# A change to a kernel

A Trainium2 kernel in raw Bass. Each change is traced through the code before it is run; then its result is given, and at the end why.

## The inputs

From the reference program:

~~~python
kernel_name = 'mk_decoder_preln_d2_seqx_r8_c795b5'
~~~

The reference program's inputs, by name, type and shape:

~~~text
x: float32 [4, 256, 256]
ctx_512: float32 [4, 512, 64]
L0_attn_q1_w: float32 [256, 256]
L0_attn_k1_w: float32 [256, 256]
L0_attn_q2_w: float32 [256, 256]
L0_attn_k2_w: float32 [256, 256]
L0_attn_v_w: float32 [256, 256]
L0_attn_o_w: float32 [256, 256]
L0_attn_lambda_param: float32 [16]
L0_xattn_Wq: float32 [2048, 256]
L0_xattn_w_kc_q: float32 [16, 128, 192]
L0_xattn_w_kc_kv: float32 [16, 128, 64]
L0_xattn_W_qr: float32 [16, 192, 64]
L0_xattn_W_kr: float32 [16, 64, 64]
L0_xattn_Wo: float32 [256, 2048]
L0_ffn_gate_weight: float32 [64, 256]
L0_ffn_inv_mapping: int32 [8, 8]
L0_ffn_mask_up_W: float32 [8, 256, 8]
L0_ffn_gate_W: float32 [8, 176, 256]
L0_ffn_gate_qa: float32 [8, 8, 8, 256]
L0_ffn_gate_qb: float32 [8, 8, 176, 8]
L0_ffn_gate_scale: float32 [8, 176]
L0_ffn_up_W: float32 [8, 176, 256]
L0_ffn_up_qa: float32 [8, 8, 8, 256]
L0_ffn_up_qb: float32 [8, 8, 176, 8]
L0_ffn_up_scale: float32 [8, 176]
L0_ffn_down_W: float32 [8, 256, 176]
L0_ffn_down_qa: float32 [8, 8, 8, 176]
L0_ffn_down_qb: float32 [8, 8, 256, 8]
L0_ffn_down_scale: float32 [8, 256]
L0_ffn_sh_gate_W: float32 [352, 256]
L0_ffn_sh_up_W: float32 [352, 256]
L0_ffn_sh_down_W: float32 [256, 352]
L1_attn_W_in: float32 [1024, 256]
L1_attn_conv_w: float32 [512, 1, 4]
L1_attn_conv_b: float32 [512]
L1_attn_W_out: float32 [256, 512]
L1_attn_W_mlp1: float32 [1024, 256]
L1_attn_W_mlp2: float32 [256, 1024]
L1_xattn_Wq: float32 [2048, 256]
L1_xattn_w_kc_q: float32 [16, 128, 192]
L1_xattn_w_kc_kv: float32 [16, 128, 64]
L1_xattn_W_qr: float32 [16, 192, 64]
L1_xattn_W_kr: float32 [16, 64, 64]
L1_xattn_Wo: float32 [256, 2048]
L1_ffn_w_gate: float32 [704, 256]
L1_ffn_w_up: float32 [704, 256]
L1_ffn_w_down: float32 [256, 704]
L1_ffn_up_reorder_index: int32 [256]
L1_ffn_down_reorder_index: int32 [704]
~~~

## The kernel

This version passes the check below. Parts that the changes do not touch are left out, as marked.

~~~python
from contextlib import ExitStack
import concourse.bass as bass
from concourse import mybir
P = 128
NB, S, D = 4, 256, 256
T = NB * S
TB = S // P
NT = T // P
KD = D // P
H = 16
HD = D // H
LC = 512
LT = LC // P
DC, DCQ, R, KH = 64, 192, 64, 128
# ... lines 15 to 18 left out
FI = 704
FC = (FI + P - 1) // P
FH = FI // 2
# ... lines 22 to 69 left out
def schedule():
    ev = []
    add = lambda *e: ev.append(e)
    n = NB * H
    def folds(layer, c, part):
# ... lines 75 to 78 left out
        elif part == 2 and layer == 0:
            add("fold_z", c)
        elif part in (1, 2):
            add("fold_y", c, part - 1)
        elif part == 3:
            add("fold_u", layer, c)
    add("norm", "A", 0)
    add("scale", "A", 0)
# ... lines 87 to 89 left out
    for i in range(n + 6):
        b, at = divmod(i, H)
# ... lines 92 to 99 left out
        if 1 <= i <= n:
            add("a_inverse", i - 1)
            add("a_scale", i - 1)
# ... lines 103 to 107 left out
        if i >= 21 and (i - 21) % H == 0:
            add("scale", "B", (i - 21) // H)
        if b + 1 < NB:
            if at == 2:
                add("norm", "A", b + 1)
            elif at == 3:
                add("scale", "A", b + 1)
            elif at == 5:
                add("xt", "A", b + 1)
            elif at == 10:
# ... lines 118 to 122 left out
        if i < NB:
            add("rope", i)
# ... lines 125 to 127 left out
    def at(unit, *events):
        forward.setdefault(unit, []).extend(events)
    def quantised(units, b):
        for k, e in zip(units, [("f_quant", b, part) for part in range(4)] + [("f_xt", b), ("f_sel", b)]):
            at(k, e)
    def tile(m, base, gates, ups, rest):
        for x in range(2):
            at(base + gates[x], ("f_g", m, x))
            at(base + ups[x], ("f_u", m, x))
        names = ("f_silu", "f_product", "f_scale", "f_rescale", "f_exponent", "f_sum", "f_round", "f_t", "f_y", "f_add")
# ... lines 138 to 148 left out
    tile(5, 63, *paired, (1,))
    last = NB - 1
    at(62, ("f_quant", last, 0, 0))
    at(63, ("f_quant", last, 1, 0))
    at(64, ("f_quant", last, 2, 0), ("f_quant", last, 3, 0))
# ... lines 154 to 167 stand in the diff
        if L == 0:
            add("xt", "B", 0)
            add("kv_turn", L, 0)
            for p in range(ahead):
                add("x_q", *divmod(p, H // 2))
        for i in range(n + 8):
            if i % H == 4 and i // H + 1 < NB:
                add("xt", "BE"[L], i // H + 1)
            if i < n:
                add("x_scores", L, i)
            if 3 <= i < n + 3:
                add("x_turn", L, i - 3, 0)
                add("x_turn", L, i - 3, 1)
            if i < n:
                add("x_exp", L, i)
            if 1 <= i <= n:
                add("x_norm", L, i - 1)
            if i >= 6 and i % 2 == 0 and i - 6 < (n, n - H)[L]:
                add("x_heads", L, (i - 6) // 2)
            if L == 1 and n - H <= i - 4 < n:
                add("x_heads", L, *placed(L, i - 4))
            p = i // 2 + ahead
            b, g = divmod(p, H // 2)
            if L == 0 and i % 2 == 1 and p < n // 2:
                add("x_q", b, g)
            if L == 1 and i % 2 == 1 and p <= n // 2:
# ... lines 194 to 196 left out
            if L == 1 and i % 2 == 0 and ahead < p <= n // 2:
                add("r_g", *divmod(p - 1, H // 2), 1)
            whole = (NB, NB - 1)[L]
            if i >= 21 and (i - 21) % H == 0 and (i - 21) // H < whole:
                add("x_out", L, (i - 21) // H, 0)
# ... lines 202 to 215 stand in the diff
                for e in gating((i - 22) // H).get((i - 22) % H, ()):
                    add(*e)
            if L == 1:
                for e in forward.pop(i, ()):
                    add(*e)
# ... lines 221 to 224 left out
    last = [e for es in gating(NB - 1).values() for e in es]
    shared = [("m_sg", 0), ("m_su", 0), ("m_sg", 1), ("m_su", 1), ("m_sy", 0), ("m_sg", 2), ("m_su", 2), ("m_sy", 1),
              ("m_sg", 3), ("m_su", 3), ("m_sy", 2), ("m_sy", 3)]
    after = {1: last[0:1], 2: last[1:2], 3: last[2:4], 5: last[4:5], 6: last[5:7], 9: last[7:8]}
# ... lines 229 to 233 left out
    both = lambda kind, b: [("norm", kind, b), ("scale", kind, b)]
    inner = {30: both("D", 0) + both("G", 0), 31: [("xt", "G", 0), ("d_x", 0)],
             32: [("d_conv", 0, 0), ("d_z", 0), ("norm", "D", 1), ("d_conv", 0, 1), ("scale", "D", 1),
                  ("norm", "G", 1), ("d_conv", 0, 2), ("scale", "G", 1)],
             33: [("xt", "G", 1), ("d_x", 1), ("d_conv", 0, 3), ("d_silu", 0)],
             34: [("d_gate", 0), ("d_conv", 1, 0), ("d_z", 1), ("norm", "D", 2), ("d_conv", 1, 1), ("scale", "D", 2),
                  ("norm", "G", 2), ("d_conv", 1, 2), ("scale", "G", 2)],
             35: [("d_out", 0), ("xt", "G", 2), ("d_x", 2), ("norm", "H", 0), ("d_conv", 1, 3), ("scale", "H", 0),
                  ("d_silu", 1)],
             36: [("d_z", 2), ("norm", "D", 3), ("d_conv", 2, 0), ("scale", "D", 3), ("norm", "G", 3),
                  ("d_conv", 2, 1), ("scale", "G", 3), ("d_gate", 1)]}
    prepare = {i: [] for i in range(len(m) + 5)}
    prepare[0].append(("w_start",))
    prepare[0].append(("w_table",))
    prepare[1].append(("w_count",))
    for what, first in ((0, 0), (1, 2), (2, 4), (3, 11)):
        for c in range(FC):
            prepare[first + c // 3].append(("w_fetch", what, c))
    rest = [("w_dmax",), ("w_dall",)] + [("w_quant", 2, p) for p in range(4)]
    for k, e in enumerate(rest):
        prepare[5 + k].append(e)
    for a in range(2):
        rest = [("w_quant", a, p) for p in range(6)] + [("w_turn", a), ("w_gather", a, 0), ("w_gather", a, 1),
# ... lines 257 to 277 left out
    rest = [("xt", "H", 0), ("d_m1", 0, 0), ("d_m1", 0, 1),
            ("d_out", 1), ("norm", "H", 1), ("d_conv", 2, 2), ("scale", "H", 1), ("d_conv", 2, 3),
            ("xt", "G", 3), ("d_x", 3), ("d_silu", 2), ("d_m2", 0), ("norm", "E", 0), ("d_conv", 3, 0), ("scale", "E", 0),
            ("d_z", 3), ("d_conv", 3, 1), ("d_gate", 2), ("d_conv", 3, 2),
            ("xt", "H", 1), ("d_m1", 1, 0), ("d_conv", 3, 3), ("d_silu", 3), ("d_m1", 1, 1),
            ("d_out", 2), ("norm", "H", 2), ("scale", "H", 2), ("fold", 0, 0), ("fold", 0, 1), ("d_gate", 3),
            ("d_m2", 1), ("norm", "E", 1), ("scale", "E", 1), ("xt", "H", 2), ("d_m1", 2, 0), ("d_m1", 2, 1),
            ("d_out", 3), ("norm", "H", 3), ("scale", "H", 3), ("fold", 0, 2), ("xt", "E", 0), ("kv_turn", 1, 0),
            ("fold", 0, 3), ("d_m2", 2), ("norm", "E", 2), ("r_g", 0, 0, 0), ("scale", "E", 2), ("fold", 1, 0),
# ... lines 287 to 289 left out
            ("scale", "E", 3), ("fold", 2, 1), ("r_g", 0, 3, 1), ("fold", 2, 2), ("fold", 2, 3),
# ... lines 291 to 320 left out
def decoder(nc, d, out):
# ... lines 322 to 325 left out
    last, attention = [{}, {}], True
# ... lines 327 to 343 left out
    norm_no = {e[1:]: n for n, e in enumerate(e for e in steps if e[0] == "norm")}
# ... lines 345 to 347 left out
    with ExitStack() as ctx:
        def sb(name, shape, dt=F32):
            return ctx.enter_context(nc.sbuf_tensor(name, shape, dt))
        def sem(name):
            return ctx.enter_context(nc.semaphore(name))
        X = sb("X", [P, NT, D])
        XN = sb("XN", [P, NT, D])
# ... lines 355 to 357 left out
        stats = sb("stats", [P, 2, TB, 6])
        mv = sb("mv", [P, 2, TB, 2])
        rstd = sb("rstd", [P, 2, 2, TB])
# ... lines 361 to 365 left out
        def halfwords(e, *dims):
            tensor, start = area(slot_of[e])
            return carve_as(psum[tensor], start, BF16, *dims)
# ... lines 369 to 402 left out
        L = carve(fold, 5632, 4, DC)
# ... lines 404 to 426 left out
        w_mask = sb("w_mask", [P, D])[:, :]
# ... lines 428 to 437 left out
        f_X = carve(flat_staged, o, 2, TB, D); o += 1024
# ... lines 439 to 444 left out
        f_TQ = carve_as(flat_staged, o, BF16, 2, FI); o += FI
        f_TT = carve_as(flat_staged, o, BF16, 2, FC, P); o += FC * P
        f_Y = carve(flat_staged, o, 2, D); o += 512
        f_T = [carve(work, at, FI) for at in (16896, 17600, 18304)]
        f_E = [carve(work, at, FI) for at in (19008, 19712, 14848)]
        f_s = sb("f_s", [P, 2, 3, NT])
# ... lines 451 to 466 left out
        m_sc = carve(work, o, NT, NX + 2); o += 528
        m_rep = carve(work, o, NT, NX + 2); o += 528
        m_wd = carve(work, o, NT, NX); o += 512
        o = 16896
        m_wdT = carve(work, o, T, rows=NX); o += 1024
        m_flat = carve(work, o, NT, NX); o += 512
        m_val = carve(work, o, NT, NX); o += 512
        m_ex = carve(work, o, NT, NX); o += 512
        m_w = carve(work, o, NT, NX); o += 512
        m_t8 = carve(work, o, NT, 8); o += 64
        m_mx = carve(work, o, NT, NE); o += 64
        m_sum = carve(work, o, NT, NE); o += 64
        m_rsum = carve(work, o, NT, NE); o += 64
        m_nm = carve(work, o, NT); o += 8
        m_rs = carve(work, o, NT); o += 8
        m_r = carve(work, o, NT); o += 8
# ... lines 483 to 489 left out
        m_scal = carve(work, o, NT, NE); o += 64
# ... lines 491 to 512 left out
        norm_stats = sem("norm_stats")
        norm_rstd = sem("norm_rstd")
        normed = sem("normed")
# ... lines 516 to 536 left out
        w_quantised = sem("w_quantised")
        f_xq_ready = sem("f_xq_ready")
        f_silu = sem("f_silu")
        f_product = sem("f_product")
        f_inverse = sem("f_inverse")
        f_scaled = sem("f_scaled")
# ... lines 543 to 549 stand in the diff
        expert_loaded = [sem(f"expert_loaded{f}") for f in range(NE)]
        expert_scaled = sem("expert_scaled")
        m_sel_ready = sem("m_sel_ready")
        m_max_ready = sem("m_max_ready")
        m_wd_ready = sem("m_wd_ready")
        m_val_ready = sem("m_val_ready")
# ... lines 556 to 564 left out
        def full(eng, e):
            eng.wait_ge(slot_full[slot_of[e]], use_of[e] + 1)
        def free(ins, e):
            ins.then_inc(slot_free[slot_of[e]], 1)
        def taken(eng, e):
            eng.wait_ge(slot_free[slot_of[e]], use_of[e] + 1)
# ... lines 571 to 587 left out
        def _(sp):
            sp.dma_start(X[:, 0:TB, :], d["x"][0].rearrange("(t p) d -> p t d", p=P)).then_inc(x_loaded[0], 16)
# ... lines 590 to 592 left out
            sp.dma_start(X[:, TB:2 * TB, :], d["x"][1].rearrange("(t p) d -> p t d", p=P)).then_inc(x_loaded[1], 16)
# ... lines 594 to 597 left out
            for b in range(2, NB):
                sp.dma_start(X[:, TB * b:TB * b + TB, :], d["x"][b].rearrange("(t p) d -> p t d", p=P))\
# ... lines 600 to 640 left out
                    sp.dma_start(r_cos, d["r_cos"]).then_inc(r_tables, 16)
                    sp.dma_start(r_sin, d["r_sin"]).then_inc(r_tables, 16)
            for b in range(NB - 1):
                sp.wait_ge(x_done, TB * (b + 1))
                sp.dma_start(out[b].rearrange("(t p) d -> p t d", p=P), X[:, TB * b:TB * b + TB, :])\
# ... lines 646 to 652 stand in the diff
        def _(pool):
            pool.memset(neg_half[:, :], -0.5).then_inc(half_set, 1)
            pool.memset(a_V, 0.0).then_inc(a_v_zeroed, 1)
            pool.wait_ge(half_set, 1)
            steps_done = [0]
            def norm(e):
                _, kind, b, *t = e
                n = norm_no[e[1:]]
                ts = slice(t[0], t[0] + 1) if t else slice(0, TB)
                pool.wait_ge(norm_stats, n + 1)
                if kind in "GH":
                    ins = pool.tensor_scalar(rstd[:, n % 2, 0, :], mv[:, n % 2, :, 1], 1e-24, 1.0 / D,
                                             ALU.max, ALU.mult)
                else:
                    ins = pool.tensor_scalar(rstd[:, n % 2, 0, ts], mv[:, n % 2, ts, 1], EPS, None, ALU.add)
# ... lines 668 to 670 left out
                pool.tensor_tensor(rstd[:, n % 2, 1, ts], rstd[:, n % 2, 0, ts], neg_half[:, ts], ALU.pow)\
                    .then_inc(norm_rstd, 1)
            def rope(e):
# ... lines 674 to 692 left out
            def w_start(e):
                full(pool, ("m_wt", NB - 1))
                for a in range(2):
                    pool.memset(w_W[:, a, FC - 1, :], 0.0).then_inc(w_zeroed, 1)
            def w_fetch(e):
                _, what, c = e
                n = min(P, FI - c * P)
# ... lines 700 to 704 left out
                elif what == 1:
# ... lines 706 to 709 left out
                else:
                    a, name = ((0, "f_gate"), (1, "f_up"))[what - 2]
                    pool.wait_ge(w_chained, 16 * FC)
                    if what == 3 and c == 0:
                        pool.wait_ge(w_quantised, 1)
                        pool.memset(w_W[:, 0, FC - 1, :], 0.0).then_inc(w_zeroed, 1)
# ... lines 716 to 719 left out
            def w_dall(e):
                pool.wait_ge(w_dmax_ready, 1)
                pool.partition_all_reduce(w_drow, w_tmp[:, 0, :], P, RMAX).then_inc(w_dall_ready, 1)
            def f_product_(e):
                n = e[1]
                if n >= TB * (NB - 1):
                    return
                for x in range(2):
                    taken(pool, ("f_u", n, x))
                pool.wait_ge(f_silu, n + 1)
# ... lines 730 to 741 stand in the diff
                i = e[1]
                pool.wait_ge(a_inverted, i + 1)
                if i >= 4:
                    full(pool, ("a_turn", i - 4))
# ... lines 746 to 752 stand in the diff
                if e[0] in tail:
                    tail[e[0]](e)
                if e[0] == "d_gate":
                    b = e[1]
                    pool.wait_ge(d_silu_ready, b + 1)
# ... lines 758 to 768 left out
        def _(act):
# ... lines 770 to 772 left out
            def xt(e):
                b = e[2]
                full(act, e)
                free(act.activation(XT[:, :, b * S:(b + 1) * S], view(e, KD, S), ACT.Copy), e)
            def a_q(e):
# ... lines 778 to 780 left out
                for m in range(2):
                    ins = act.activation(a_QM[:, e[1] % 2, m, :], view(e, S), ACT.Copy, scale=qmask[:, m:m + 1])
                free(ins, e)
            def a_v(e):
# ... lines 785 to 787 left out
                for t in range(TB):
                    dst = a_V[:, b % 2, t, :].rearrange("p (h c) -> p h c", c=32)[:, :, 0:HD]
                    src = view(e, TB, H, HD)[:, t]
                    ins = act.activation(dst, src, ACT.Copy)
# ... lines 792 to 803 left out
            def a_turn(e):
                p, t = divmod(e[1], 2)
                full(act, e)
                free(act.activation(a_AT[:, 2 * p % 8:2 * p % 8 + 2, :, t * P:(t + 1) * P], view(e, 2, TB, P),
                                    ACT.Copy), e)
            def copy_to(dst, *dims, **kw):
                def f(e):
                    full(act, e)
                    free(act.activation(dst(e), view(e, *dims, **kw), ACT.Copy), e)
                return f
            def kv_turn(e):
                _, lay, b = e
                full(act, e)
                for t in range(2):
                    for half in range(2):
                        ins = act.activation(kv_keys(b, half, t), kv_slot(e, t), ACT.Copy)
                free(ins, e)
            def x_q(e):
# ... lines 822 to 824 left out
                free(act.activation(x_Q[lay][(H // 2 * b + g) % PAIRS[lay]], view(e, S), ACT.Copy), e)
# ... lines 826 to 867 left out
            def m_wx(e):
# ... lines 869 to 872 left out
                free(act.activation(m_WX[:, f % 3, :], view(e, T), ACT.Copy), e)
# ... lines 874 to 882 left out
            def d_x(e):
# ... lines 884 to 890 left out
                free(act.activation(d_XP[:, b % 2, :, TAPS - 1:XPAD], view(e, DI // P, S), ACT.Copy), e)
# ... lines 892 to 907 left out
            def fold_n(e):
# ... lines 909 to 911 left out
                free(act.activation(N[0:rows, 4 * c:4 * c + 4], view(e, 4, 2, DC, rows=rows), ACT.Copy), e)
            def fold_y(e):
# ... lines 914 to 916 left out
                for h in range(2):
                    src = view(e, 2, 512)[:, h, 0:KD * DCQ].rearrange("p (k q) -> p k q", k=KD)
                    act.activation(Y[:, :, g, 2 * h, :], src[:, :, 0:P], ACT.Copy)
                    for x in range(2):
                        at = 64 * x + 32 * h
                        ins = act.activation(Y[:, :, g, 1, at:at + 32], src[:, :, P + 32 * x:P + 32 * x + 32],
                                             ACT.Copy)
                free(ins, e)
            def w_turn(e):
                full(act, e)
                src = halfwords(e, KD, FC * P)[:, :, 0:FI]
                free(act.activation(w_QT, src, ACT.Copy), e)
            def w_gather(e):
                _, a, k = e
                full(act, e)
                src = view(e, 2, 512)[:, :, 0:FH]
                free(act.activation(w_in[a][:, k, :].rearrange("p (a b) -> p a b", a=2), src, ACT.Copy), e)
            def f_xt(e):
                full(act, e)
                at = columns(e)
                src = halfwords(e, KD, S)[:, :, at]
                free(act.activation(f_XT[:, e[1] % 2, :, at], src, ACT.Copy), e)
            def f_sel(e):
                full(act, e)
                at = columns(e)
                free(act.activation(f_XS[:, e[1] % 2, :, at], view(e, KD, S)[:, :, at], ACT.Copy), e)
            def f_silu_(e):
                n = e[1]
                for x in range(2):
                    taken(act, ("f_g", n, x))
                if n >= 2:
                    act.wait_ge(f_product, n - 1)
# ... lines 949 to 954 stand in the diff
                _, lay, i = e
                if lay == 1:
                    act.wait_ge(x_inverted, i + 1)
                    for a in range(2):
                        ins = act.activation(x_P[:, i % 3, a, :], x_P[:, i % 3, a, :], ACT.Copy,
                                             scale=x_r[:, i % 4, a:a + 1])
                    ins.then_inc(x_norm_ready, 1)
            def f_t(e):
# ... lines 963 to 968 stand in the diff
            todo = {"xt": xt, "a_q": a_q, "a_v": a_v, "a_exp": a_exp, "a_turn": a_turn,
                    "kv_turn": kv_turn, "x_q": x_q, "r_q": x_q,
                    "fold_n": fold_n,
                    "fold_l": copy_to(lambda e: L, 4, DC),
                    "fold_z": copy_to(lambda e: Z[:, :, 4 * DC * e[1]:4 * DC * (e[1] + 1)], KD, 4 * DC),
# ... lines 974 to 977 left out
                    "w_row": copy_to(lambda e: w_rows[e[1]], FI),
                    "f_xt": f_xt, "f_sel": f_sel,
                    "f_silu": f_silu_, "f_rescale": f_rescale, "f_t": f_t, "x_norm": x_norm,
# ... lines 981 to 983 left out
            for e in steps:
                if e[0] in todo:
                    todo[e[0]](e)
        @block.vector
        def _(dve):
            chain, tap = [0], {}
            def link(ins):
                chain[0] += 1
                ins.then_inc(dve_step, 1)
                dve.wait_ge(dve_step, chain[0])
            def norm(e):
                _, kind, b, *one = e
                n = norm_no[e[1:]]
                tiles = one or range(TB)
                if kind in "GH":
                    if kind == "G":
                        dve.wait_ge(normed, TB * (norm_no[("D", b)] + 1))
                    for t in range(TB):
                        src = XN[:, TB * b + t, :]
                        ins = dve.scalar_tensor_tensor(out=d_J, in0=src, scalar=1.0, in1=src, op0=ALU.mult,
                                                       op1=ALU.mult, accum_out=mv[:, n % 2, t, 1:2])
                        if t == TB - 1:
                            ins.then_inc(norm_stats, 1)
                        else:
                            link(ins)
                    return
                if kind == "A":
# ... lines 1011 to 1018 stand in the diff
                dve.wait_ge(norm_rstd, n + 1)
                if kind in "GH":
                    g = gh_no[(kind, b)]
                    if g >= 2:
                        full(dve, ("xt", *gh[g - 2]))
                    for t in range(TB):
                        dve.tensor_scalar(d_N[:, TB * (g % 2) + t, :], XN[:, TB * b + t, :],
                                          rstd[:, n % 2, 1, t:t + 1], None, ALU.mult).then_inc(normed, 1)
                    return
                for t in one or range(TB):
                    dve.tensor_scalar(XN[:, TB * b + t, :], X[:, TB * b + t, :], mv[:, n % 2, t, 0:1],
                                      rstd[:, n % 2, 1, t:t + 1], ALU.subtract, ALU.mult)\
                        .then_inc(normed, 1)
# ... lines 1032 to 1037 left out
            def x_out(e):
                _, lay, b, t = e
                full(dve, e)
                x = X[:, TB * b + t, :]
                free(dve.tensor_tensor(x, view(e, D), x, ALU.add), e)
                taken(dve, e)
            def a_scores(e):
                i = e[1]
                full(dve, e)
                dve.tensor_reduce(a_nm[:, i % 4, :], view(e, 4, S), AX.X, ALU.max, negate=True)\
# ... lines 1048 to 1067 left out
            def residual(e):
                b = e[-1]
                full(dve, e)
                xb = X[:, TB * b:TB * b + TB, :]
# ... lines 1072 to 1074 left out
            def x_scores(e):
                i = e[2]
                full(dve, e)
                dve.tensor_reduce(x_nm[:, i % 4, :], view(e, 2, LC), AX.X, ALU.max, negate=True)\
# ... lines 1079 to 1096 left out
            def m_gate(e):
                b = e[1]
                ts = slice(TB * b, TB * b + TB)
# ... lines 1100 to 1104 left out
                dve.tensor_reduce(m_nm[:, ts], view(e, TB, NX), AX.X, ALU.max, negate=True).then_inc(m_max_ready, 1)
            def m_top(e):
                _, b, t = e
                ts, n = slice(TB * b, TB * b + TB), TB * b + t
# ... lines 1109 to 1125 left out
            def m_flat_(e):
                b = e[1]
                ts = slice(TB * b, TB * b + TB)
# ... lines 1129 to 1137 left out
            def m_soft(e):
                b = e[1]
                ts = slice(TB * b, TB * b + TB)
# ... lines 1141 to 1258 left out
            def to_fp8(v, e, q):
                exponents(v, e)
                link(dve.tensor_tensor(v, v, e, ALU.add))
                return dve.tensor_tensor(q, v, e, ALU.subtract)
            def w_table(e):
# ... lines 1264 to 1275 left out
            def w_count(e):
                full(dve, e)
                free(dve.tensor_scalar(w_mask, view(e, D), 0.0, None, ALU.is_gt), e)
                taken(dve, e)
            def w_dmax(e):
                dve.wait_ge(w_fetched[2], 16 * FC)
                dve.wait_ge(w_zeroed, 2)
                dve.tensor_reduce(w_tmp[:, 0, :], w_W[:, 0].rearrange("p c o -> p o c"), AX.X, ALU.max,
                                  apply_absolute_value=True).then_inc(w_dmax_ready, 1)
            def w_scaled(a, part):
                w = w_W[:, 1 if a == 0 else 0]
                if a == 2:
# ... lines 1288 to 1290 left out
                    link(dve.tensor_tensor(w, w, w_tmp[:, 1:2, :].to_broadcast([P, FC, D]),
                                           ALU.mult))
                elif part == 0:
                    dve.wait_ge(w_fetched[a], 16 * FC)
                    if a == 1:
                        dve.wait_ge(w_zeroed, 3)
                    link(dve.tensor_tensor(w, w,
                                           w_mask.unsqueeze(1).to_broadcast([P, FC, D]), ALU.mult))
                elif part == 1:
                    link(dve.tensor_reduce(w_max[:, 0, :], w, AX.X, ALU.max, apply_absolute_value=True))
# ... lines 1301 to 1303 left out
                    link(over_range(w_max, 0, FC, w_max[:, 0, :]))
                else:
                    for c in range(FC):
                        link(dve.tensor_scalar(w[:, c, :], w[:, c, :], w_max[:, 2, c:c + 1], None,
                                               ALU.mult))
            def w_quant(e):
                _, a, part = e
                w = w_W[:, 1 if a == 0 else 0]
                first = 1 if a == 2 else 3
                if part < first:
                    w_scaled(a, part)
                elif part == first:
                    exponents(w, w_tmp)
                elif part == first + 1:
                    link(dve.tensor_tensor(w, w, w_tmp, ALU.add))
                else:
                    dve.tensor_tensor(w_down if a == 2 else w_Q, w, w_tmp, ALU.subtract)\
                        .then_inc(w_quantised, 1)
            def f_quant(e):
                _, b, part, *one = e
# ... lines 1324 to 1342 stand in the diff
                    if b >= 2 and tiles[0] == 0:
                        full(dve, ("f_xt", b - 2))
                    link(dve.tensor_tensor(v, v, x, ALU.add))
                    dve.tensor_tensor(f_XQ[:, b % 2, ts], v, x, ALU.subtract).then_inc(f_xq_ready, 1)
            def dequantise(e, a, dst):
# ... lines 1348 to 1350 left out
                free(dve.scalar_tensor_tensor(out=dst[:, at], in0=view(e, FH), scalar=f_s[:, 0, 1, n:n + 1],
                                              in1=w_rows[a][:, at], op0=ALU.mult, op1=ALU.mult), e)
            def f_g(e):
# ... lines 1354 to 1357 left out
                if n >= 2:
                    dve.wait_ge(f_silu, n - 1)
                dequantise(e, 0, f_G[:, n % 2, :])
            def f_u(e):
                dequantise(e, 1, f_T[e[1] % 3])
            def f_scale(e):
                n = e[1]
                dve.wait_ge(f_product, n + 1)
                link(dve.tensor_reduce(f_s[:, 1, 0, n:n + 1], f_T[n % 3], AX.X, ALU.max,
                                       apply_absolute_value=True))
                over_range(f_s[:, 1], n, 1, f_s[:, 1, 0, n:n + 1]).then_inc(f_inverse, 1)
            def f_product_(e):
                n = e[1]
                if n >= TB * (NB - 1):
                    for x in range(2):
                        taken(dve, ("f_u", n, x))
                    dve.wait_ge(f_silu, n + 1)
# ... lines 1375 to 1383 stand in the diff
                link(dve.tensor_scalar(f_E[n % 3].bitcast(I32), f_T[n % 3].bitcast(I32), EXPONENT, None,
# ... lines 1385 to 1396 stand in the diff
                if n >= 2:
# ... lines 1398 to 1404 stand in the diff
                    "m_a2": m_a2, "m_y": m_y, "m_sy": residual,
                    "norm": norm, "scale": scale, "a_k": a_k, "a_heads": a_heads, "a_scores": a_scores, "a_inverse": a_inverse, "a_mix": a_mix,
                    "a_out": residual,
                    "x_scores": x_scores, "x_norm": x_norm, "x_heads": x_heads, "x_out": x_out}
            for e in steps:
                if e[0] in todo:
                    todo[e[0]](e)
        @block.tensor
        def _(pe):
# ... lines 1414 to 1417 left out
            def xt(e):
                _, kind, b = e
                if xt_no[(kind, b)] == 0:
                    pe.wait_ge(ident_loaded, 16)
                pe.wait_ge(normed, TB * (norm_no[(kind, b)] + 1))
                o = view(e, KD, TB, P)
                for t in range(TB):
                    for k in range(KD):
                        if kind in "GH":
                            src = d_N[:, TB * (gh_no[kind, b] % 2) + t, k * P:(k + 1) * P]
                        else:
                            src = XN[:, TB * b + t, k * P:(k + 1) * P]
                        ins = pe.transpose(o[:, k, t, :], src, ident[:, :])
# ... lines 1431 to 1433 left out
            def a_in(w):
                def f(e):
# ... lines 1436 to 1439 left out
                    elif g == 0:
# ... lines 1441 to 1632 left out
            def part(f, at, *dims, **kw):
# ... lines 1634 to 1750 left out
            def w_count(e):
                pe.wait_ge(w_tables, 1)
                return group(view(e, D), [(ones16, w_hit[:, k, :]) for k in range(KD)])
            def w_turn(e):
                a = e[1]
                pe.wait_ge(w_quantised, a + 2)
                o = halfwords(e, KD, FC * P)
                for c in range(FC):
                    n = min(P, FI - c * P)
# ... lines 1760 to 1770 left out
            def w_row(e):
                for c in range(FC):
                    n = min(P, FI - c * P)
                    ins = pe.matmul(view(e, FI)[:, c * P:c * P + n], w_max[0:n, 1, c:c + 1].to_broadcast([n, P]),
                                    ident[0:n, 0:n], start=True, stop=True)
                return ins
            def f_xt(e):
                _, b, *one = e
                pe.wait_ge(f_xq_ready, b + 1 + (one[0] if one else 0))
                o = halfwords(e, KD, S)
                for t in one or range(TB):
# ... lines 1782 to 1785 left out
            def f_sel(e):
                b = e[1]
                taken(pe, ("f_xt", *e[1:]))
# ... lines 1789 to 1793 left out
            def hidden(e):
                name, n, x = e
                a = 0 if name == "f_g" else 1
                b, t = divmod(n, TB)
                taken(pe, ("f_sel", b, t) if b == NB - 1 else ("f_sel", b))
                taken(pe, ("w_gather", a, 1))
                return group(view(e, FH), [(f_XS[:, b % 2, k, t * P:(t + 1) * P], w_in[a][:, k, x * FH:(x + 1) * FH])
# ... lines 1801 to 1807 stand in the diff
                    ins = pe.transpose(o[0:m, c, :], f_TQ[:, n % 2, c * P:c * P + m], ident16)
                return ins
# ... lines 1810 to 1815 stand in the diff
                    pairs.append((f_TT[0:m, n % 2, c, :], w_down[0:m, c, :]))
                return group(view(e, D), pairs)
            todo = {"w_count": w_count, "w_turn": w_turn, "w_gather": w_gather, "w_row": w_row, "f_xt": f_xt,
                    "f_sel": f_sel, "f_g": hidden, "f_u": hidden, "f_t": f_t, "f_y": f_y,
                    "d_x": d_x, "d_z": wide_in(d_win, lambda e: 4), "d_out": d_out, "d_m1": d_m1, "d_m2": d_m2,
# ... lines 1821 to 1828 left out
            for e in steps:
                if e[0] in PE_STEPS:
# ... lines 1831 to 1835 left out
                    todo[e[0]](e).then_inc(slot_full[s], 1)
def host_layout(i):
# ... lines 1838 to 1857 left out
    def rope(length, dim):
# ... lines 1859 to 1864 left out
    cos, sin = rope(LC, DC)
    a["k_cos"], a["k_sin"] = (w.reshape(LT, P, DC).transpose(1, 0, 2) for w in (cos, sin))
    cos, sin = rope(S, DCQ)
    main = np.r_[0:64, QH:QH + 64]
    rest = [np.r_[64:QH], np.r_[QH + 64:DCQ]]
    both = np.concatenate([rest[0], rest[0], rest[1], rest[1]])
    a["r_cos"], a["r_sin"] = (np.stack([w.T[main], w.T[both]], axis=1) for w in (cos, sin))
    chunks = np.zeros((8, P, CHUNK), np.float32)
    for lay in range(2):
        w = {n: f(f"L{lay}_xattn_{n}") for n in ("Wq", "w_kc_q", "w_kc_kv", "W_qr", "W_kr", "Wo")}
# ... lines 1875 to 1888 left out
        for c in range(4):
            h = slice(4 * c, 4 * c + 4)
            for at, v in ((CQR, qr), (CKR, kr), (CKC, kc), (CWQ, wq), (CKV, kvw), (CWO, wo)):
                part = v[:, h].reshape(v.shape[0], -1)
# ... lines 1893 to 1976 left out
~~~

## The check

Each version is built for the chip and then run in the instruction-level simulator with its race detector on. The run must end, and the outputs must be finite and agree with the reference within bounds. A version can fail by a data race, a semaphore race, a deadlock, NaN or inf, wrong values, a read of memory that it has not written, or a refusal by the build. The simulator fills memory that was never written with NaN and refuses most reads of bytes that still belong to an earlier tile. The race detector takes semaphore waits and drains, with what follows from them, as order. Queue order serves between TensorE's matmuls and transposes, except in the row-tile case below; on another engine it does not order a compute instruction's write after an earlier compute instruction's read, whatever the distance. It also counts as data races, when nothing orders them, two engines on one PSUM bank and 32-partition quadrant, reads included; two matmuls from different row tiles of one tiling mode into one bank and quadrant; and two Pool instructions in which different Q7 cores both read or both write the same 16 partitions, the cores being counted from each operand's start partition. A wait on an engine's compute instruction covers its earlier compute instructions. Most reads of SBUF or PSUM bytes last written under another tensor's name are refused, padding included.

## Change 1, to the kernel above

~~~diff
--- before.py
+++ after.py
@@ -154,14 +154,13 @@
     at(65, ("f_product", 5), ("f_scale", 4), ("f_rescale", 4), ("f_xt", last, 0))
     at(66, ("f_exponent", 4), ("f_sum", 4), ("f_sel", last, 0), ("f_scale", 5), ("f_rescale", 5))
     at(67, ("f_g", 6, 0), ("f_u", 6, 0), ("f_round", 4), ("f_t", 4), ("f_exponent", 5), ("f_sum", 5), ("f_g", 6, 1),
-       ("f_u", 6, 1), ("f_silu", 6))
-    at(68, ("f_y", 4), ("f_round", 5), ("f_t", 5), ("f_product", 6), ("f_add", 4))
-    at(69, *[("f_quant", last, part, 1) for part in range(4)], ("f_xt", last, 1), ("f_y", 5), ("f_scale", 6),
-       ("f_rescale", 6), ("f_add", 5))
-    at(70, ("f_sel", last, 1), ("f_exponent", 6), ("f_sum", 6))
-    at(71, ("f_g", 7, 0), ("f_g", 7, 1), ("f_u", 7, 0), ("f_u", 7, 1), ("f_round", 6), ("f_silu", 7), ("f_t", 6),
-       ("f_product", 7), ("f_scale", 7), ("f_y", 6), ("f_rescale", 7), ("f_exponent", 7), ("f_sum", 7), ("f_round", 7),
-       ("f_add", 6), ("f_t", 7), ("f_y", 7), ("f_add", 7))
+       ("f_silu", 6), ("f_u", 6, 1), ("f_y", 4), ("f_round", 5), ("f_product", 6))
+    at(68, ("f_add", 4), ("f_quant", last, 0, 1), ("f_t", 5), ("f_quant", last, 1, 1), ("f_quant", last, 2, 1),
+       ("f_quant", last, 3, 1), ("f_y", 5), ("f_xt", last, 1), ("f_scale", 6), ("f_rescale", 6), ("f_sel", last, 1),
+       ("f_exponent", 6), ("f_sum", 6), ("f_round", 6), ("f_add", 5))
+    at(69, ("f_g", 7, 0), ("f_g", 7, 1), ("f_silu", 7), ("f_u", 7, 0), ("f_u", 7, 1), ("f_t", 6), ("f_product", 7),
+       ("f_scale", 7), ("f_rescale", 7), ("f_exponent", 7), ("f_sum", 7), ("f_round", 7), ("f_y", 6), ("f_add", 6),
+       ("f_t", 7), ("f_y", 7), ("f_add", 7))
     def latent(L):
         nxt = "CF"[L]
         ahead = AHEAD[L]
@@ -202,14 +201,12 @@
             if i >= 22 and (i - 22) % H == 0 and (i - 22) // H < whole:
                 add("x_out", L, (i - 22) // H, 1)
                 add("norm", nxt, (i - 22) // H)
-            if i >= 23 and (i - 23) % H == 0 and (i - 23) // H < whole:
+            if L == 0 and i >= 23 and (i - 23) % H == 0 and (i - 23) // H < whole:
                 add("scale", nxt, (i - 23) // H)
             for t in range(TB):
                 if L == 1 and i == n - H + 12 + 8 * t:
                     add("x_out", L, NB - 1, t)
                     add("norm", nxt, NB - 1, t)
-                if L == 1 and i == n - H + 13 + 8 * t:
-                    add("scale", nxt, NB - 1, t)
             if i < n and i % H == 3 and i // H + 1 < NB:
                 add("kv_turn", L, i // H + 1)
             if L == 0 and i >= 23 and (i - 22) // H < NB - 1:
@@ -543,7 +540,10 @@
         f_exponents = sem("f_exponents")
         f_summed = sem("f_summed")
         f_rounded = sem("f_rounded")
+        f_copied = sem("f_copied")
+        last_rounded = sem("last_rounded")
         x_done = sem("x_done")
+        last_done = sem("last_done")
         r_ready = sem("r_ready")
         m_loaded = sem("m_loaded")
         m_inv_loaded = sem("m_inv_loaded")
@@ -646,7 +646,7 @@
                     .then_inc(out_stored, 16)
             for t in range(TB):
                 m = TB * (NB - 1) + t
-                sp.wait_ge(x_done, m + 1)
+                sp.wait_ge(last_done, t + 1)
                 sp.dma_start(out[NB - 1, t * P:(t + 1) * P, :], X[:, m, :]).then_inc(out_stored, 16)
             sp.wait_ge(out_stored, 16 * (NB + 1))
         @block.gpsimd
@@ -730,12 +730,20 @@
                 pool.tensor_tensor(f_T[n % 3], f_T[n % 3], f_SG[:, n % 2, :], ALU.mult).then_inc(f_product, 1)
             def f_sum(e):
                 n = e[1]
-                if n >= TB * (NB - 1):
+                if n == NT - 1:
                     return
                 pool.wait_ge(f_exponents, n + 1)
                 pool.tensor_tensor(f_T[n % 3], f_T[n % 3], f_E[n % 3], ALU.add).then_inc(f_summed, 1)
+            def f_round(e):
+                n = e[1]
+                if n == NT - 2:
+                    pool.wait_ge(f_summed, n + 1)
+                    full(pool, ("f_t", n - 2))
+                    pool.tensor_tensor(f_TQ[:, n % 2, :], f_T[n % 3], f_E[n % 3], ALU.subtract).then_inc(f_rounded, 1)
             def f_add(e):
                 n = e[1]
+                if n >= TB * (NB - 1):
+                    return
                 taken(pool, ("f_y", n))
                 pool.tensor_tensor(X[:, n, :], X[:, n, :], f_Y[:, n % 2, :], ALU.add).then_inc(x_done, 1)
             def a_scale(e):
@@ -746,7 +754,7 @@
                 pool.tensor_tensor(a_A[:, i % 4], a_P[:, i % 3, :, 0, :],
                                    by_map(a_r, i)[:, :, 0].unsqueeze(2).to_broadcast([P, 2, S]), ALU.mult)\
                     .then_inc(a_scaled, 1)
-            tail = {"rope": rope, "a_scale": a_scale, "w_start": w_start, "w_fetch": w_fetch, "w_dall": w_dall, "f_product": f_product_, "f_sum": f_sum, "f_add": f_add}
+            tail = {"rope": rope, "a_scale": a_scale, "w_start": w_start, "w_fetch": w_fetch, "w_dall": w_dall, "f_product": f_product_, "f_sum": f_sum, "f_round": f_round, "f_add": f_add}
             for e in steps:
                 if e[0] == "norm":
                     norm(e)
@@ -949,6 +957,8 @@
                 act.activation(f_SG[:, n % 2, :], f_G[:, n % 2, :], ACT.Silu).then_inc(f_silu, 1)
             def f_rescale(e):
                 n = e[1]
+                if n >= TB * (NB - 1):
+                    return
                 act.wait_ge(f_inverse, n + 1)
                 act.activation(f_T[n % 3], f_T[n % 3], ACT.Copy, scale=f_s[:, 1, 2, n:n + 1]).then_inc(f_scaled, 1)
             def x_norm(e):
@@ -963,6 +973,9 @@
                 n = e[1]
                 full(act, e)
                 src = halfwords(e, FC, P)
+                if n == NT - 1:
+                    free(act.activation(f_TT[:, n % 2, 0:FC - 2, :], src[:, 0:FC - 2, :], ACT.Copy), e)
+                    return
                 act.activation(f_TT[:, n % 2, 0:FC - 1, :], src[:, 0:FC - 1, :], ACT.Copy)
                 free(act.activation(f_TT[0:FI - (FC - 1) * P, n % 2, FC - 1, :],
                                     src[0:FI - (FC - 1) * P, FC - 1, :], ACT.Copy), e)
@@ -1011,8 +1024,13 @@
                     dve.wait_ge(x_loaded[b], 16)
                 for t in tiles:
                     link(dve.bn_stats(stats[:, n % 2, t, :], X[:, TB * b + t, :]))
-                    dve.bn_aggr(mv[:, n % 2, t, :], stats[:, n % 2, t, :]).then_inc(norm_stats, 1) \
-                        if t == tiles[-1] else link(dve.bn_aggr(mv[:, n % 2, t, :], stats[:, n % 2, t, :]))
+                    if kind == "F" and t == tiles[-1]:
+                        dve.bn_aggr(mv[:, n % 2, t, :], stats[:, n % 2, t, :]).then_inc(norm_stats, 1)
+                        dve.wait_ge(norm_stats, n + 1)
+                    elif t == tiles[-1]:
+                        dve.bn_aggr(mv[:, n % 2, t, :], stats[:, n % 2, t, :]).then_inc(norm_stats, 1)
+                    else:
+                        link(dve.bn_aggr(mv[:, n % 2, t, :], stats[:, n % 2, t, :]))
             def scale(e):
                 _, kind, b, *one = e
                 n = norm_no[e[1:]]
@@ -1324,19 +1342,21 @@
                 tiles = one or range(TB)
                 ts, ns = slice(tiles[0], tiles[-1] + 1), slice(TB * b + tiles[0], TB * b + tiles[-1] + 1)
                 v, x = f_X[:, b % 2, ts], f_Xt[:, ts]
+                n = norm_no[("F", b, *one)]
                 if part == 0:
-                    if one:
-                        dve.wait_ge(normed, TB * norm_no[("F", b, 0)] + one[0] + 1)
-                    else:
-                        dve.wait_ge(normed, TB * (norm_no[("F", b)] + 1))
-                    link(dve.tensor_tensor(v, XN[:, ns, :], w_mask.unsqueeze(1).to_broadcast([P, len(tiles), D]),
-                                           ALU.mult))
+                    for t in tiles:
+                        link(dve.scalar_tensor_tensor(out=f_X[:, b % 2, t], in0=X[:, TB * b + t, :],
+                                                      scalar=mv[:, n % 2, t, 0:1], in1=w_mask, op0=ALU.subtract,
+                                                      op1=ALU.mult))
                     link(dve.tensor_reduce(f_s[:, 0, 0, ns], v, AX.X, ALU.max, apply_absolute_value=True))
                 elif part == 1:
+                    dve.wait_ge(norm_rstd, n + 1)
+                    link(dve.tensor_tensor(f_s[:, 0, 0, ns], f_s[:, 0, 0, ns], rstd[:, n % 2, 1, ts], ALU.mult))
                     link(over_range(f_s[:, 0], ns.start, len(tiles), f_s[:, 0, 0, ns]))
                     for t in tiles:
                         at = f_X[:, b % 2, t]
-                        link(dve.tensor_scalar(at, at, f_s[:, 0, 2, TB * b + t:TB * b + t + 1], None, ALU.mult))
+                        link(dve.tensor_scalar(at, at, rstd[:, n % 2, 1, t:t + 1],
+                                               f_s[:, 0, 2, TB * b + t:TB * b + t + 1], ALU.mult, ALU.mult))
                 elif part == 2:
                     exponents(v, x)
                 else:
@@ -1375,9 +1395,15 @@
                     dve.tensor_tensor(f_T[n % 3], f_T[n % 3], f_SG[:, n % 2, :], ALU.mult).then_inc(f_product, 1)
             def f_sum(e):
                 n = e[1]
+                if n == NT - 1:
+                    dve.wait_ge(f_exponents, n + 1)
+                    link(dve.tensor_tensor(f_T[n % 3], f_T[n % 3], f_E[n % 3], ALU.add))
+            def f_rescale(e):
+                n = e[1]
                 if n >= TB * (NB - 1):
-                    dve.wait_ge(f_exponents, n + 1)
-                    dve.tensor_tensor(f_T[n % 3], f_T[n % 3], f_E[n % 3], ALU.add).then_inc(f_summed, 1)
+                    dve.wait_ge(f_inverse, n + 1)
+                    dve.tensor_scalar(f_T[n % 3], f_T[n % 3], f_s[:, 1, 2, n:n + 1], None, ALU.mult)\
+                        .then_inc(f_scaled, 1)
             def f_exponent(e):
                 n = e[1]
                 dve.wait_ge(f_scaled, n + 1)
@@ -1385,12 +1411,29 @@
                                        ALU.bitwise_and))
                 dve.tensor_scalar(f_E[n % 3], f_E[n % 3], FP8_NORMAL, FP8_ROUND, ALU.max, ALU.mult)\
                     .then_inc(f_exponents, 1)
+            def f_add(e):
+                n = e[1]
+                if n >= TB * (NB - 1):
+                    taken(dve, ("f_y", n))
+                    dve.tensor_tensor(X[:, n, :], X[:, n, :], f_Y[:, n % 2, :], ALU.add).then_inc(last_done, 1)
             def f_round(e):
                 n = e[1]
-                dve.wait_ge(f_summed, n + 1)
+                if n == NT - 2:
+                    return
+                if n < NT - 1:
+                    dve.wait_ge(f_summed, n + 1)
                 if n >= 2:
                     full(dve, ("f_t", n - 2))
-                dve.tensor_tensor(f_TQ[:, n % 2, :], f_T[n % 3], f_E[n % 3], ALU.subtract).then_inc(f_rounded, 1)
+                dve.tensor_tensor(f_TQ[:, n % 2, :], f_T[n % 3], f_E[n % 3], ALU.subtract)\
+                    .then_inc(f_rounded if n < NT - 1 else last_rounded, 1)
+            def f_t(e):
+                n = e[1]
+                if n == NT - 1:
+                    full(dve, e)
+                    src, dst = halfwords(e, FC, P), f_TT[:, n % 2]
+                    m = FI - (FC - 1) * P
+                    dve.tensor_copy(dst[:, FC - 2, :], src[:, FC - 2, :]).then_inc(f_copied, 1)
+                    dve.tensor_copy(dst[0:m, FC - 1, :], src[0:m, FC - 1, :]).then_inc(f_copied, 1)
             def f_y(e):
                 n = e[1]
                 full(dve, e)
@@ -1398,7 +1441,7 @@
                     dve.wait_ge(x_done, n - 1)
                 free(dve.scalar_tensor_tensor(out=f_Y[:, n % 2, :], in0=view(e, D), scalar=f_s[:, 1, 1, n:n + 1],
                                               in1=w_drow, op0=ALU.mult, op1=ALU.mult), e)
-            todo = {"f_product": f_product_, "f_sum": f_sum, "w_table": w_table, "w_count": w_count, "w_dmax": w_dmax, "w_quant": w_quant, "f_quant": f_quant, "f_g": f_g,
+            todo = {"f_product": f_product_, "f_sum": f_sum, "f_rescale": f_rescale, "f_add": f_add, "f_t": f_t, "w_table": w_table, "w_count": w_count, "w_dmax": w_dmax, "w_quant": w_quant, "f_quant": f_quant, "f_g": f_g,
                     "f_u": f_u, "f_scale": f_scale, "f_exponent": f_exponent, "f_round": f_round, "f_y": f_y,
                     "d_x": d_x, "d_conv": d_conv_, "d_out": d_out, "d_m2": d_m2, "r_g": r_g,
                     "m_gate": m_gate, "m_top": m_top, "m_flat": m_flat_, "m_soft": m_soft, "m_su": m_su, "m_xe": m_xe, "m_a": m_a, "m_gated": m_gated,
@@ -1801,7 +1844,10 @@
                                            for k in range(KD)])
             def f_t(e):
                 n = e[1]
-                pe.wait_ge(f_rounded, n + 1)
+                if n < NT - 1:
+                    pe.wait_ge(f_rounded, n + 1)
+                else:
+                    pe.wait_ge(last_rounded, 1)
                 o = halfwords(e, FC, P)
                 for c in range(FC):
                     m = min(P, FI - c * P)
@@ -1810,6 +1856,8 @@
             def f_y(e):
                 n = e[1]
                 taken(pe, ("f_t", n))
+                if n == NT - 1:
+                    pe.wait_ge(f_copied, 2)
                 pairs = []
                 for c in range(FC):
                     m = min(P, FI - c * P)
~~~

### Trace

1. Hunks in order.
- Schedule 65–71: `f_*` events of tiles 4–7 are repacked into units 67–69.
- `latent`: "scale" for kind F is removed, batched and per-tile.
- Semaphores `f_copied`, `last_rounded` and `last_done` are added.
- SP: the last two stores wait on `last_done`.
- Pool: `f_sum` now covers n ≤ 6, `f_round` n = 6 is new, and `f_add` covers only n < 6.
- ACT: `f_rescale` covers n < 6; `f_t` for n = 7 copies chunks 0:FC-2 only.
- DVE norm F: a wait follows the last `bn_aggr`.
- DVE `f_quant`: reads X, mv and rstd instead of XN.
- DVE gains `f_rescale` (n ≥ 6), `f_add` 6 and 7, and the `f_t` 7 copies, and keeps `f_sum` 7. `f_round` skips 6 and signals `last_rounded` for 7.
- PE: `f_t` 7 waits on `last_rounded`; `f_y` 7 also waits on `f_copied` 2.

2. Removed F scales: does any `normed` wait starve? The waits have the form `TB * (norm_no[...] + 1)`. F norms are added only inside `latent(1)`, while the visible D, G, H and E norms stand in the lists before it. Kinds A to E are thus numbered below F, and their counts are untouched. The only F consumer shown was `f_quant`, which no longer waits on `normed`.

3. Does `f_quant` read a finished `mv`? For b = 0, tile 0's `bn_aggr` is linked. Tile 1's increments `norm_stats` and is followed by `dve.wait_ge(norm_stats, n + 1)`. Keys exist: `("F", b)` for b < 3, and `("F", 3, 0)` and `("F", 3, 1)` for the last batch. Could a later norm overwrite the slot first? Number F0, F1, F2, F30, F31 as k to k+4. F30 (unit 60) shares a slot with F1, and F31 (unit 68) with F2. `f_silu` 5 must precede `f_product` 5 at unit 65, so `f_quant` 2 lies before 68. Tiles 2 and 3 lie earlier, though their units are left out. DVE links separate the reads from the new `bn_aggr`, and Pool's rstd write waits on `norm_stats`, which covers them.

4. Arithmetic of `f_quant`: part 0 gives (X − mean)·mask and its absolute maximum. Part 1 waits on `norm_rstd`, multiplies the maximum by rstd, then scales v by rstd and the inverse. rstd is positive, so this is the old value up to rounding. Two [P,1] fp32 scalars share a dtype, which is legal. X was last written by `x_out`, closed by `taken(dve, e)`.

5. `f_scaled` has two incrementers: ACT for n = 0..5, DVE for 6 and 7. Can DVE's increment meet an ACT wait value? DVE's `f_exponent` 5 (unit 67) waits `f_scaled >= 6` before DVE reaches `f_rescale` 6 (unit 68). So all six ACT increments are in first; 7 and 8 come from DVE alone.

6. `f_rounded` likewise: DVE 0..5, Pool 6. Pool's `f_round` 6 follows `f_sum` 6, which waits `f_exponents >= 7`. DVE signals that after `f_round` 5 in its program, and a wait on an engine's compute instruction covers its earlier compute instructions. Increment 7 therefore follows increment 6. Pool's own read after write has `pool.wait_ge(f_summed, 7)`. Overwriting `f_TQ[:, 0]` waits for `f_t` 4 to be full. Tile 7 uses DVE: `f_sum` 7 is linked, `f_round` 7 waits for `f_t` 5, and PE waits `last_rounded >= 1`.

7. Adds and stores: Pool raises `x_done` to 6. SP's largest wait on it is TB·3 = 6, and DVE `f_y` 7 waits for 6. DVE `f_add` 6 and 7 wait on `taken(dve, ("f_y", n))`, then raise `last_done` to 1 and 2, which SP awaits in turn. `f_Y[:, 0]` for tile 6 waits `x_done >= 5`, so `f_add` 4 has finished.

8. Does the new order make a cycle? Unit 67: `f_g` 6 twice precedes `f_silu` 6, and both `f_u` 6 precede `f_product` 6. Unit 68: norm F31 stands before the forward events, so Pool reaches it before `f_add` 4. DVE's `f_quant` part 1 gets its `norm_rstd`. Unit 69: `f_t` 6 needs Pool's `f_round` 6 of unit 68; `f_product` 7 needs `f_silu` 7, earlier in the unit. Every printed wait points to an earlier event, or to an earlier engine of the same event. The slot waits in front of PE steps are left out.

9. `f_t` 7 in PSUM. PE writes six transposes into `o = halfwords(e, FC, P)`: FC = (704 + 127)//128 = 6 chunks of 128 bf16, that is 256 bytes each and 1536 bytes per partition in all. That fits in one 2 KiB bank. ACT does `full(act, e)` and reads `src[:, 0:FC - 2, :]`, bytes 0–1023. DVE does `full(dve, e)` and reads `src[:, FC - 2, :]`, bytes 1024–1279, then chunk 5, bytes 1280–1535, on partitions 0–63. ACT covers all 128 partitions, so the quadrants overlap.

10. Does anything order ACT against DVE there? Both wait on the same `slot_full` increment. DVE's copies signal `f_copied`, which only PE's `f_y` 7 awaits. ACT's copy signals `slot_free`, which PE awaits through `taken(pe, ("f_t", n))`. DVE waits on no ACT result between `full(dve, e)` and its copies; its next wait is `full` for `f_y` 7, after them. ACT waits on nothing of DVE's either. The Trainium skill's PSUM page says ScalarE and VectorE reads of one bank and quadrant collide even on disjoint columns, and the check counts reads.

11. Could the area straddle two banks? With a start 1024 bytes into a bank, chunks 0–3 would end exactly at the boundary and the split would be clean. `area(slot_of[e])` is left out. The printed views use 512-word strides (`view(e, 2, 512)`, `view(e, 2, LC)`), which suggests bank-sized areas starting on banks. A half-bank start is possible but nothing printed indicates it.

12. Remaining accesses: `f_TT[:, 1]` was last read by `f_y` 5, earlier on PE than `f_t` 7, so the full wait covers both writers. ACT and DVE write disjoint chunks, and PE awaits both. The new copies into SBUF are legal.

13. Weighing: semaphore counts, order and values close on printed lines. The open place is the tile-7 PSUM evacuation, where ACT and DVE read a 1536-byte area with no order between them. Unless that area begins mid-bank, the race detector should report a PSUM bank conflict there. The forecast is a data race; the doubt is the unseen slot start.

Verdict before the run: it fails with a data race (chance of passing: 24 in 100).

### Result

The version failed with a data race.

~~~text
PsumBankConflict: PSUM bank conflict (core 0): Activation READ(banks2_3) and the earlier DVE READ(banks2_3) both use PSUM bank 2, partitions 0-31, and nothing orders them: the earlier instruction is DVE instruction #1778 and engine Activation is only synchronized with DVE instructions through #1774.
Prior Instruction I-6795 : DVE TensorCopy out=[dt.bfloat16@staged_set+14592:[[18432, 64], [1, 128]]] in=[dt.bfloat16@banks2_3_set+640:[[2048, 64], [1, 128]]]  update:S[f_copied]++1
Current Instruction I-3265 : ACT Activation wait:S[slot_full7]>=64 out=[dt.bfloat16@staged_set+13952:[[18432, 128], [1, 512]]] in=[dt.bfloat16@banks2_3_set:[[2048, 128], [1, 512]], 0, 1, 0] func=ActivationFunctionType.Copy  update:S[slot_free7]++1
~~~

## Trying a fix

Steps 9 and 10 found it. In the message, DVE TensorCopy I-6795 is chunk 5 at banks2_3_set+640, 64 partitions; ACT I-3265 reads 512 elements at offset 0 after slot_full7 >= 64. Both use bank 2, partitions 0-31, and ACT must wait for f_copied.

~~~diff
--- before.py
+++ after.py
@@ -975,4 +975,5 @@
                 src = halfwords(e, FC, P)
                 if n == NT - 1:
+                    act.wait_ge(f_copied, 2)
                     free(act.activation(f_TT[:, n % 2, 0:FC - 2, :], src[:, 0:FC - 2, :], ACT.Copy), e)
                     return
~~~

ACT now starts its tile-7 copy after both DVE copies have signalled f_copied, so the two engines' reads of bank 2 are ordered, and slot_free then covers all readers. DVE needs no ACT result between full and its copies, so no cycle appears; the count 2 is exact. The split of the copies stays. The doubt is a second fault behind this one, in f_y 7, the last adds or the stores. Chance of passing: 88 in 100.

The patched version passed the check.

The pass confirms that waiting for both DVE copies removes the conflict in the simulator; the patched version was not run on a chip. The patch cures the fault and keeps the split, but gives up the overlap of ACT's tile-7 copy with DVE's two copies. ACT's `slot_free` increment now follows both DVE reads too, so PE's `f_copied` wait repeats an order already given. The printed lines show no second place to mend.

## Why change 1 failed

The rule that decides the case stands in the check and in the Trainium skill's PSUM page: two engines that use one bank and quadrant with nothing to order them can collide, reads included, even where their bytes are disjoint. Before change 1, ACT alone copied all six chunks of every tile.

A chip is exposed too: by that page, overlapping reads raise `PSUM_COLLISION` and mostly return wrong data. This kernel on a chip: not run.

The trace in hindsight. The forecast was right, and steps 9 and 10 decided it. Step 11 rested on the left-out `area(slot_of[e])` and inferred the start from 512-word strides; the message settles that doubt, since it places both reads in one bank. Steps 3 and 8 also leaned on left-out units and slot waits; the patched version keeps that schedule and those `f_quant` lines, so in the simulator they hold.

To carry over. When a change splits the evacuation of one PSUM tile between ScalarE and VectorE, check that the two reads lie in different banks or 32-partition quadrants or that a wait orders them; disjoint columns and a later wait by the consumer do not separate them.
